# A change to a kernel

A Trainium2 kernel in raw Bass. Each change is traced through the code before it is run; then its result is given, and at the end why.

## The inputs

From the reference program:

~~~python
kernel_name = 'mk_gnn_preln_d2_gnn_r8_747c07'
~~~

The reference program's inputs, by name, type and shape:

~~~text
x: float32 [12500, 64]
src: int32 [200000]
dst: int32 [200000]
edge_attr_64: float32 [200000, 64]
L0_gnn_W_l: float32 [64, 256]
L0_gnn_b_l: float32 [256]
L0_gnn_W_r: float32 [64, 256]
L0_gnn_b_r: float32 [256]
L0_gnn_W_e: float32 [64, 256]
L0_gnn_att: float32 [4, 64]
L0_gnn_bias: float32 [64]
L0_gnn_gamma: float32 [64]
L0_gnn_beta: float32 [64]
L1_gnn_w_l: float32 [64, 64]
L1_gnn_w_r: float32 [64, 64]
L1_gnn_b: float32 [64]
~~~

## The kernel

This version passes the check below.

~~~python
import numpy as np
N, E, F, H = 12500, 200000, 64, 4
NB = 98
NP = NB * 128
NT = 1563
NS = 1664
G = 128
NIT = NS // G
NHALF = NS // 16
WC = 66
MC = H * WC
AC = 329
CH = NS * 128 // 32
BIGNEG = -1.0e30
def build(nc, x, src_t, dst_t, dfirst, ea, w_l, b_l, w_r, b_r, w_e, rep, bias, v_l, v_r, cst, trow, out):
    import concourse.bass as bass
    from concourse import mybir
    f32, bf16, i32 = mybir.dt.float32, mybir.dt.bfloat16, mybir.dt.int32
    ALU, ACT, AX = mybir.AluOpType, mybir.ActivationFunctionType, mybir.AxisListType
    ds = bass.ds
    V, A, P, Q, S = nc.vector, nc.scalar, nc.tensor, nc.gpsimd, nc.sync
    def sb(name, shape, dt=f32):
        return nc.alloc_sbuf_tensor(name, shape, dt).ap()
    def dram(name, shape, dt=f32):
        return nc.dram_tensor(name, shape, dt, kind="Internal").ap()
    BIG = sb("BIG", [128, 26000 + NS * 4])
    AL = sb("AL", [128, NS * 4])
    LM = BIG[:, 26000:26000 + NS * 4]
    X0, SCR = BIG[:, 0:NB * F], BIG[:, NB * F:2 * NB * F]
    def tab(k):
        return BIG[:, 12560 + k * NS:12560 + (k + 1) * NS]
    X = AL[:, 0:NB * F]
    C = sb("C", [128, 128 + 128 + 13 + 2])
    ident, iota, sidx, padm = C[:, 0:128], C[:, 128:256], C[:, 256:269], C[:, 269:270]
    pidx = C[:, 270:271]
    Wz = sb("Wz", [128, MC])
    Wzs = sb("Wzs", [128, MC])
    Wr = sb("Wr", [128, 2, MC])
    Wb = BIG[0:1, 32070:32070 + 2 * MC].rearrange("p (t c) -> p t c", c=MC)
    a8 = sb("a8", [128, MC])
    REP = sb("REP", [128, 256 + 192])
    W2 = sb("W2", [128, F])
    Wl2 = sb("Wl2", [128, 2, F])
    allone = sb("allone", [128, 128])
    ones = allone[0:1, :]
    zall = sb("zall", [128, 16, 2, F])
    zo = sb("zo", [128, 2, 256])
    tmp = sb("tmp", [128, MC])
    oh = sb("oh", [128, 4, 4, 128])
    mS = sb("mS", [128, 4, 16], i32)
    mR = sb("mR", [128, 4, 16])
    alq = sb("alq", [128, 2, 64])
    lmS = sb("lmS", [128, 4, 64])
    sm = sb("sm", [128, 17, NB])
    bT = sm.rearrange("p k b -> p (k b)")[0:1, 0:NS].bitcast(i32)
    sc2 = sb("sc2", [128, 3])
    rc = sb("rc", [128, NB])
    rb = sb("rb", [128, 12, AC])
    rbf_ = rb.rearrange("p s c -> p (s c)")
    rB = rbf_[:, 0:2048].bitcast(bf16).rearrange("p (h s e) -> p h s e", h=2, e=128)
    ohT = rbf_[:, 2048:3072].rearrange("p (q s n) -> p q s n", q=2, n=128)
    hw = rbf_[:, 0:2048].rearrange("p (g h f) -> p g h f", h=4, f=F)
    PS = nc.alloc_psum_tensor("PS", [128, 8, 512], f32).ap()
    hD = dram("hD", [NP, F])
    h2D = dram("h2D", [NP, F])
    keyD = dram("keyD", [1, NS * 128 + 2])
    metaS = dram("metaS", [NHALF + 2, 128, 16], i32)
    metaR = dram("metaR", [NHALF + 2, 128, 16])
    relD = dram("relD", [NHALF + 1, 16 * 128], bf16)
    tabD = dram("tabD", [3, NS], i32)
    zD = dram("zD", [NS // 4, 128, 8 * F])
    lmD = dram("lmD", [NHALF + 2, 128, 64])
    class Tick:
        def __init__(self, name):
            self.s, self.n = nc.alloc_semaphore(name), 0
        def on(self, ins, k=1):
            ins.then_inc(self.s, k)
            self.n += k
            return ins
        def wait(self, *engines):
            for e in engines:
                e.wait_ge(self.s, self.n)
    class Flow:
        def __init__(self, name):
            self.s, self.n, self.eng = nc.alloc_semaphore(name), 0, None
        def take(self, eng, k=1):
            assert self.eng in (None, eng)
            self.eng = eng
            self.n += k
            eng.wait_ge(self.s, self.n)
        def close(self):
            if self.n:
                self.eng.wait_ge(self.s, self.n).then_inc(self.s, -self.n)
            self.n, self.eng = 0, None
    def take1(eng, sem):
        eng.wait_ge(sem, 1).then_inc(sem, -1)
    def close(*flows):
        for f in flows:
            f.close()
    sv, sa, sp, sg = Tick("sv"), Tick("sa"), Tick("sp"), Tick("sg")
    nsem = [0]
    def dsem():
        nsem[0] += 1
        return Tick(f"d{nsem[0]}")
    def dma(eng, o, i, t):
        t.on(eng.dma_start(o, i), 16)
    def v(ins):
        sv.on(ins)
        sv.wait(V)
    def barrier():
        nc.all_engine_barrier()
    def bc(ap, shape):
        return ap.to_broadcast(shape)
    dW, dC, dX, dT = dsem(), dsem(), dsem(), dsem()
    X03, X3 = (t.rearrange("p (b f) -> p b f", f=F) for t in (X0, X))
    dF = tab(7)[0:1, 0:NT].bitcast(i32)
    dma(A, dF, dfirst, dT)
    TR = tab(8)[0:1, 0:NT]
    dma(S, TR, trow, dT)
    dma(A, C, cst, dC)
    dT.wait(S)
    dma(S, X03, x.rearrange("(b p) f -> p b f", p=128), dX)
    def by_head(t, rows):
        return t[rows, :].rearrange("p (h c) -> p h c", c=WC)
    Wz4 = by_head(Wz, slice(0, 128))
    Wr4 = Wr.rearrange("p t (h c) -> p t h c", c=WC)
    a84 = by_head(a8, slice(0, 128))
    Wb4 = Wb.rearrange("p t (h c) -> p t h c", c=WC)
    dma(S, REP, rep, dW)
    dma(S, Wz4[0:64, :, 0:F], w_l.rearrange("k (h f) -> k h f", f=F), dW)
    dma(S, Wz4[64:128, :, 0:F], w_e.rearrange("k (h f) -> k h f", f=F), dW)
    sg.on(Q.memset(Wr, 0.0))
    sg.wait(S)
    for t in range(2):
        dma(S, Wr4[64 * t:64 * t + 64, t, :, 0:F], w_r.rearrange("k (h f) -> k h f", f=F), dW)
    dma(S, Wb4[:, 0, :, 0:F], b_l.rearrange("(o h f) -> o h f", o=1, f=F), dW)
    dma(S, Wb4[:, 1, :, 0:F], b_r.rearrange("(o h f) -> o h f", o=1, f=F), dW)
    dma(S, W2[0:64, :], v_l, dW)
    dma(S, W2[64:128, :], v_r, dW)
    for h in range(H):
        dma(S, Wl2[(h % 2) * 64:(h % 2) * 64 + 64, h // 2, :], w_l[:, h * F:(h + 1) * F], dW)
    sg.on(Q.memset(allone, 1.0))
    ONE = tab(1)[:, 0:NT]
    sg.on(Q.memset(ONE, 1.0))
    sg.on(Q.memset(a84[:, :, 64:65], 1.0))
    sg.on(Q.memset(a84[:, :, 65:66], -1.0))
    pad = zall[0:1, 0, 0, 0:1]
    sg.on(Q.memset(pad, -5.0))
    dK = dsem()
    sg.wait(S)
    dma(S, keyD[:, 0:1], pad, dK)
    dma(S, keyD[:, NS * 128 + 1:NS * 128 + 2], pad, dK)
    TB, CMP = tab(0), tab(6)[:, 0:NT]
    dT.wait(V)
    dC.wait(V, P)
    prow, fbi = tab(9)[0:1, 0:NT], tab(10)[0:1, 0:NT].bitcast(i32)
    v(V.tensor_scalar(fbi, dF, 7, None, ALU.arith_shift_right))
    v(V.tensor_copy(prow, fbi))
    v(V.tensor_tensor(prow, prow, TR, ALU.add))
    v(V.memset(prow[:, 0:1], 0.0))
    sv.wait(P)
    sg.wait(P)
    for c in range(4):
        w = min(512, NT - 512 * c)
        sp.on(P.matmul(PS[:, c, 0:w], ones, prow[:, 512 * c:512 * c + w], start=True, stop=True))
    sp.wait(A)
    for c in range(4):
        w = min(512, NT - 512 * c)
        sa.on(A.copy(TB[:, 512 * c:512 * c + w], PS[:, c, 0:w]))
    sa.wait(V)
    sg.wait(V)
    cnt, bst, b128, eoff, bcl = (sm[:, i, 0:13] for i in range(11, 16))
    for k in range(13):
        v(V.scalar_tensor_tensor(CMP, TB[:, 0:NT], sidx[:, k:k + 1], ONE, ALU.is_le, ALU.mult, accum_out=cnt[:, k:k + 1]))
    v(V.tensor_scalar(cnt, cnt, -1.0, None, ALU.add))
    v(V.tensor_tensor(bst, sidx, cnt, ALU.subtract))
    v(V.tensor_scalar(b128, bst, 128.0, None, ALU.mult))
    v(V.tensor_scalar(bcl, bst, float(NB - 1), None, ALU.min))
    v(V.tensor_scalar(eoff, cnt, 128.0, None, ALU.mult))
    tI = sb("tI", [128, 3, 13], i32)
    v(V.tensor_copy(tI[:, 0, :], cnt))
    v(V.tensor_copy(tI[:, 1, :], bcl))
    v(V.tensor_copy(tI[:, 2, :], eoff))
    sv.wait(Q, S)
    dG, dB = dsem(), dsem()
    dI = tab(2).bitcast(i32).rearrange("p (k e) -> p k e", e=128)
    sI = tab(3).bitcast(i32).rearrange("p (k e) -> p k e", e=128)
    for k in range(13):
        for o, t in ((dI, dst_t), (sI, src_t)):
            dG.on(Q.indirect_dma_start(o[:, k, :], None, t,
                                       bass.IndirectOffsetOnAxis(tI[:, 0, k:k + 1], 0)), 16)
    with nc.allow_non_contiguous_dma(reason="two small tables, once"):
        for r in range(2):
            dma(S, tabD[r, :].rearrange("(k p) -> p k", p=128), tI[:, 1 + r, :], dB)
    dB.wait(S)
    halves = slice(0, NB // 2), slice(NB // 2, NB)
    def squared(to, frm):
        sv.wait(A)
        sa.on(A.activation(to, frm, ACT.Square))
        return sa.n
    def layernorm_relu(xin, hout, s3, t0, to, t):
        mean, var, rstd = sm[:, t0, :], sm[:, t0 + 1, :], sm[:, t0 + 2, :]
        to, full, there = to.rearrange("(b p) f -> p b f", p=128), [128, NB // 2, F], []
        for b in halves:
            v(V.tensor_reduce(mean[:, b], xin[:, b], AX.X, ALU.add))
            v(V.tensor_scalar(mean[:, b], mean[:, b], 1.0 / F, None, ALU.mult))
            v(V.tensor_tensor(hout[:, b], xin[:, b], bc(mean[:, b].unsqueeze(2), full), ALU.subtract))
            there.append(squared(s3[:, b], hout[:, b]))
        for k, b in enumerate(halves):
            V.wait_ge(sa.s, there[k])
            v(V.tensor_reduce(var[:, b], s3[:, b], AX.X, ALU.add))
            v(V.tensor_scalar(var[:, b], var[:, b], 1.0 / F, 1e-5, ALU.mult, ALU.add))
            sv.wait(A)
            sa.on(A.activation(var[:, b], var[:, b], ACT.Sqrt))
            there[k] = sa.n
        for k, b in enumerate(halves):
            V.wait_ge(sa.s, there[k])
            v(V.reciprocal(rstd[:, b], var[:, b]))
            v(V.scalar_tensor_tensor(hout[:, b], hout[:, b], 0.0, bc(rstd[:, b].unsqueeze(2), full), ALU.max, ALU.mult))
            sv.wait(S)
            dma(S, to[:, b], hout[:, b], t)
    dX.wait(V)
    H0 = AL[:, 0:NB * F]
    H03 = H0.rearrange("p (b f) -> p b f", f=F)
    dH = dsem()
    layernorm_relu(X03, H03, SCR.rearrange("p (b f) -> p b f", f=F), 8, hD, dH)
    dG.wait(V)
    RELf, SF, DFf, V1, V2 = tab(4), tab(5), tab(6), tab(7), tab(8)
    REL, DF = (t.rearrange("p (k e) -> p k e", e=128) for t in (RELf, DFf))
    v(V.tensor_copy(SF, tab(3).bitcast(i32)))
    v(V.tensor_copy(DFf, tab(2).bitcast(i32)))
    for k in range(13):
        sv.on(V.tensor_scalar(REL[:, k, :], DF[:, k, :], b128[:, k:k + 1], None, ALU.subtract))
    sv.wait(V, P)
    RB = BIG[:, 31200:31200 + NS // 2].bitcast(bf16)
    v(V.tensor_copy(RB, RELf))
    sv.wait(S)
    tI3, slot, past = sb("tI3", [128, 13], i32), sm[:, 6, 0:13], sm[:, 7, 0:13]
    v(V.tensor_scalar(tI3, tI[:, 0, :], 127, None, ALU.bitwise_and))
    v(V.tensor_copy(slot, tI3))
    v(V.tensor_scalar(past, slot, float(NB), float(NB * AC - F), ALU.is_ge, ALU.mult))
    v(V.scalar_tensor_tensor(slot, slot, float(AC), past, ALU.mult, ALU.subtract))
    v(V.tensor_copy(tI3, slot))
    sv.wait(S)
    with nc.allow_non_contiguous_dma(reason="a small table, once"):
        dma(S, tabD[2, :].rearrange("(k p) -> p k", p=128), tI3, dB)
    dM = dsem()
    dma(S, relD[0:NHALF].rearrange("(k a) (b e) -> (a b) k e", a=8, e=128), RB.rearrange("p (k e) -> p k e", e=128), dM)
    dma(S, relD[NHALF:NHALF + 1].rearrange("a (b e) -> (a b) e", e=128), RB[0:16, 0:128], dM)
    v(V.tensor_scalar(V1, RELf, 0.0, None, ALU.is_ge))
    v(V.scalar_tensor_tensor(V2, RELf, 127.0, V1, ALU.is_le, ALU.mult))
    v(V.scalar_tensor_tensor(V1, DFf, 1.0, V2, ALU.add, ALU.mult))
    v(V.tensor_scalar(V2, V1, -1.0, None, ALU.add))
    sv.wait(S)
    dma(S, keyD[:, 1:1 + NS * 128].rearrange("o (k p e) -> (o p) k e", p=128, e=128),
        V2.rearrange("p (k e) -> p k e", e=128), dK)
    MR, MS = tab(9), tab(10).bitcast(i32)
    for which, frm, to in ((0, RELf, MR), (1, SF, MS)):
        for k in range(13):
            bk = which * 4 + k // 4
            sp.on(P.transpose(PS[:, bk, (k % 4) * 128:(k % 4) * 128 + 128], frm[:, k * 128:k * 128 + 128], ident))
        sp.wait(V)
        for q in range(4):
            w = min(512, NS - 512 * q)
            sv.on(V.tensor_copy(to[:, 512 * q:512 * q + w], PS[:, which * 4 + q, 0:w]))
    sv.wait(S)
    MR3 = MR.rearrange("p (a c) -> p a c", c=16)
    dma(S, metaR[0:NHALF].rearrange("a p c -> p a c"), MR3, dM)
    dma(S, metaR[NHALF:NHALF + 2].rearrange("a p c -> p a c"), MR3[:, 0:2, :], dM)
    MS3 = MS.rearrange("p (a c) -> p a c", c=16)
    dma(S, metaS[0:NHALF].rearrange("a p c -> p a c"), MS3, dM)
    dma(S, metaS[NHALF:NHALF + 2].rearrange("a p c -> p a c"), MS3[:, 0:2, :], dM)
    dW.wait(V, P)
    sg.wait(V)
    lin = sm[:, 5, 0:4]
    prod = tmp[:, 0:256].rearrange("p (h f) -> p h f", f=F)
    attv = REP[:, 0:256].rearrange("p (h f) -> p h f", f=F)
    def extend(w4, n):
        v(V.tensor_tensor(prod[n], w4[:, :, 0:F], attv[n], ALU.mult))
        v(V.tensor_reduce(lin[n], prod[n], AX.X, ALU.add))
        v(V.tensor_scalar(w4[:, :, 64], lin[n], 0.2, None, ALU.mult))
        v(V.tensor_scalar(w4[:, :, 65], lin[n], -0.2, None, ALU.mult))
    v(V.tensor_scalar(a84[:, :, 0:F], attv, 0.8, None, ALU.mult))
    v(V.tensor_tensor(Wb4[:, 0, :, 0:F], Wb4[:, 0, :, 0:F], Wb4[:, 1, :, 0:F], ALU.add))
    extend(Wz4, slice(0, 128))
    for t in range(2):
        extend(Wr4[64 * t:64 * t + 64, t], slice(64 * t, 64 * t + 64))
    extend(Wb4[:, 0, :, :], slice(0, 1))
    v(V.tensor_copy(Wzs, Wz))
    v(V.tensor_tensor(Wzs[0:64, :], Wzs[0:64, :], Wr[0:64, 0, :], ALU.add))
    v(V.tensor_scalar(Wl2, Wl2, 0.25, None, ALU.mult))
    barrier()
    sp.on(P.matmul(PS[:, 0, 0:MC], ones, Wb[:, 0, :], start=True, stop=True))
    sp.wait(V)
    v(V.tensor_copy(tmp, PS[:, 0, 0:MC]))
    sv.wait(P)
    z4 = zo.rearrange("p t (u c) -> p (t u) c", c=128)
    at = {}
    for p in range(NB // 2 + 1):
        if p < NB // 2:
            if p >= 2:
                P.wait_ge(sa.s, at["copy", p - 2])
            sp.on(P.transpose(PS[:, p % 2, 0:128], H0[:, 128 * p:128 * p + 128], ident))
            if p >= 4:
                A.wait_ge(sp.s, at["mul", 2 * p - 7])
            sp.wait(A)
            sa.on(A.copy(z4[:, p % 4, :], PS[:, p % 2, 0:128]))
            at["copy", p] = sa.n
        if p >= 1:
            p -= 1
            P.wait_ge(sa.s, at["copy", p])
            for b in (2 * p, 2 * p + 1):
                if b >= 6:
                    P.wait_ge(sv.s, at["out", b - 6])
                m = PS[:, 2 + b % 6, 0:MC]
                sp.on(P.matmul(m, z4[:, p % 4, :], Wr[:, b % 2, :], start=True, stop=True))
                at["mul", b] = sp.n
                sp.wait(V)
                sv.on(V.tensor_tensor(BIG[:, b * MC:(b + 1) * MC], m, tmp, ALU.add))
                at["out", b] = sv.n
    sv.wait(S)
    dma(S, bT, tabD[0:1, :], dB)
    dB.wait(S, V, P)
    dM.wait(S)
    dK.wait(S)
    dH.wait(S, Q)
    barrier()
    def sems(name, n):
        return [nc.alloc_semaphore(f"{name}{i}") for i in range(n)]
    def flows(name, n):
        return [Flow(f"{name}{i}") for i in range(n)]
    NQ = G // 4
    hs = sems("hs", 8)
    assert [q.num for q in hs] == list(range(hs[0].num, hs[0].num + 8))
    es, st, ms, mr, mb, mf = flows("es", 4), flows("st", 4), flows("ms", 4), flows("mr", 4), flows("mb", 2), flows("mf", 2)
    gf, t_rdy, zo_rdy, oh_rdy, m_rdy, dv_done, go, fin = flows("p1_", 8)
    Q.inc_swdge_sem(hs, [64] * 8, mode="add")
    for q in st:
        S.sem_inc(q.s, 16)
    S.sem_inc(mf[1].s, 1)
    S.sem_inc(dv_done.s, 4)
    def load_src(row, slot):
        S.dma_start(mS[:, slot, :], metaS[row, :, :].rearrange("a p c -> (a p) c")).then_inc(ms[slot].s, 16)
    msf = Flow("msf")
    S.sem_inc(msf.s, 2)
    for half in range(2):
        load_src(ds(half, 1), half)
    barrier()
    def load_rel_turned(row, p):
        S.dma_start(rB[:, p, :, :].rearrange("p s e -> p (s e)"),
                    relD[row, :].rearrange("a c -> (a c)").partition_broadcast(128)).then_inc(mb[p].s, 16)
    class Table:
        made = {}
        def __init__(self, eng, tab, i, name, top):
            self.eng, self.tab, self.i, self.top = eng, tab, i, top
            if name not in self.made:
                self.made[name] = [eng.alloc_register(f"{name}{j}") for j in range(16)]
            self.regs = self.made[name]
        def __call__(self, j):
            if j % 16 == 0:
                self.eng.load(self.regs, self.tab[0:1, ds(self.i * G + j, 16)])
            return self.eng.snap(self.regs[j % 16], min_val=0, max_val=self.top)
    def ahead(eng, ap):
        eng.lower_ap(ap)
        return ap
    def load_rel(row, slot):
        S.dma_start(mR[:, slot, :], metaR[row, :, :].rearrange("a p c -> (a p) c")).then_inc(mr[slot].s, 16)
    def onehots(q):
        if q % 4 == 0:
            mrv.take(V)
        k = q % 4
        return V.tensor_tensor(oh[:, q % 4, :, :], bc(iota.unsqueeze(1), [128, 4, 128]),
                               bc(mR[:, (q // 4) % 4, 4 * k:4 * k + 4].unsqueeze(2), [128, 4, 128]), ALU.is_equal)
    def onehot(eng, q, k):
        j = 4 * (q % 4) + k
        return eng.tensor_scalar(oh[:, q % 4, k, :], iota, mR[:, (q // 4) % 4, j:j + 1], None, ALU.is_equal)
    def onehots_turned(q):
        p = (q // 4) % 2
        if q % 4 == 0:
            mb[p].take(V, 16)
        k = q % 4
        return V.tensor_scalar(ohT[:, q % 2, :, :], rB[:, p, 4 * k:4 * k + 4, :], pidx, None, ALU.is_equal)
    load_rel_turned(ds(0, 1), 0)
    for q in range(2):
        onehots_turned(q).then_inc(oh_rdy.s, 1)
    close(mb[0])
    with nc.Fori(0, NIT) as i:
        et = Table(S, tabD[1:2, :], i, "e", NT * 128 - 128)
        for j in range(G):
            if j % 16 == 12:
                half = j // 16
                msf.take(S)
                load_src(ds(i * (G // 16) + half + 2, 1), (half + 2) % 4)
                mf[(half + 1) % 2].take(S)
                load_rel_turned(ds(i * (G // 16) + half + 1, 1), (half + 1) % 2)
            if j % 4 == 0:
                st[(j // 4) % 4].take(S, 16)
                S.sem_inc(gf.s, 1)
            S.dma_start(zall[:, j % 16, 1, :], ea[ds(et(j), 128), :]).then_inc(es[(j // 4) % 4].s, 16)
        for j in range(G):
            q = j // 4
            if j % 16 == 0:
                Q.inc_swdge_sem(hs[q % 8:q % 8 + 4], [64] * 4, mode="sub")
                Q.sem_inc(go.s, 1)
                ms[(j // 16) % 4].take(Q, 16)
            if j % 4 == 0:
                gf.take(Q)
            Q.indirect_dma_start(zall[:, j % 16, 0, :], None, hD,
                                 bass.IndirectOffsetOnAxis(mS[:, (j // 16) % 4, j % 16:j % 16 + 1], 0)
                                 ).then_inc(hs[q % 8], 16)
        pt = Table(P, bT, i, "pb", NB - 1)
        def turn(p):
            for j in (2 * p, 2 * p + 1):
                if j % 16 == 0:
                    take1(P, go.s)
                if j % 4 == 0:
                    P.wait_ge(hs[(j // 4) % 8], 64)
                    es[(j // 4) % 4].take(P, 64)
                ins = P.transpose(PS[:, p % 2, (j % 2) * 128:(j % 2) * 128 + 128],
                                  zall[:, j % 16, :, :].rearrange("p t f -> p (t f)"), ident)
            ins.then_inc(t_rdy.s, 1)
        def products(j):
            xr = ahead(P, BIG[:, ds(pt(j) * MC, MC)])
            if j % 4 == 0:
                oh_rdy.take(P)
            dv_done.take(P)
            if j % 2 == 0:
                zo_rdy.take(P)
            m = PS[:, 2 + j % 4, 0:MC]
            P.matmul(m, zo[:, (j // 2) % 2, (j % 2) * 128:(j % 2) * 128 + 128], Wz, start=True, stop=False)
            P.matmul(m, ohT[:, (j // 4) % 2, j % 4, :], xr, start=False, stop=True).then_inc(m_rdy.s, 1)
        turn(0)
        for p in range(G // 2):
            if p + 1 < G // 2:
                turn(p + 1)
            products(2 * p)
            products(2 * p + 1)
        for p in range(G // 2):
            t_rdy.take(A)
            A.copy(zo[:, p % 2, :], PS[:, p % 2, 0:256]).then_inc(zo_rdy.s, 1)
            if p % 2 == 1:
                q = p // 2
                A.dma_start(zD[ds(i * NQ + q, 1), :, :].rearrange("a p c -> (a p) c"),
                            zall[:, 4 * (q % 4):4 * (q % 4) + 4, :, :].rearrange("p s t f -> p (s t f)")
                            ).then_inc(st[q % 4].s, 16)
        def keep_alpha(half):
            V.tensor_copy(AL[:, ds(i * (4 * G) + 64 * half, 64)], alq[:, half % 2, :])
        for j in range(G):
            m_rdy.take(V)
            if j % 4 == 3:
                onehots_turned(j // 4 + 2).then_inc(oh_rdy.s, 1)
            if j % 16 == 12:
                V.sem_inc(mf[(j // 16) % 2].s, 1)
            if j % 16 == 9 and j > 16:
                keep_alpha(j // 16 - 1)
            for h in range(H):
                m = PS[:, 2 + j % 4, h * WC:(h + 1) * WC]
                k = V.scalar_tensor_tensor(m, m, 0.0, a84[:, h, :], ALU.max, ALU.mult,
                                           accum_out=alq[:, (j // 16) % 2, 4 * (j % 16) + h:4 * (j % 16) + h + 1])
            k.then_inc(dv_done.s, 1)
            if j % 16 == 15:
                V.sem_inc(msf.s, 1)
        V.drain().then_inc(fin.s, 1)
        fin.take(V)
        keep_alpha(G // 16 - 1)
        close(*es, *st, *ms, *mb, *mf, msf, gf, t_rdy, zo_rdy, oh_rdy, m_rdy, dv_done, fin)
    barrier()
    for q in st + ms[0:2]:
        S.wait_ge(q.s, 16)
    D, Fl, AT = BIG[:, 0:CH + 2], BIG[:, 6660:6660 + CH + 1], BIG[:, 13320:13320 + CH]
    dD = dsem()
    kf = keyD[0, :]
    for h in range(4):
        rows = bass.AP(kf.tensor, 0, [[CH, 32], [1, CH + 2]])
        dma(S, D[h:128:4, :], rows, dD)
    AL4 = AL.rearrange("p (j c h) -> p c j h", c=52, h=4)
    v(V.tensor_copy(LM.rearrange("p (c j h) -> p c j h", j=32, h=4), AL4))
    sv.wait(P)
    def move(q, o, i):
        if q % 2:
            sa.on(A.copy(o, i))
        else:
            sv.on(V.tensor_copy(o, i))
    marks = []
    for q in range(13):
        if q >= 4:
            sv_n, sa_n = marks[q - 4]
            P.wait_ge(sv.s, sv_n)
            P.wait_ge(sa.s, sa_n)
        for r in range(4):
            sp.on(P.transpose(PS[:, q % 4, r * 128:r * 128 + 128], LM[:, (4 * q + r) * 128:(4 * q + r) * 128 + 128], ident))
        sp.wait(A if q % 2 else V)
        move(q, AT[:, q * 512:q * 512 + 512], PS[:, q % 4, :])
        marks.append((sv.n, sa.n))
    dD.wait(V)
    v(V.tensor_tensor(Fl, D[:, 1:CH + 2], D[:, 0:CH + 1], ALU.not_equal))
    v(V.tensor_scalar(Fl, Fl, BIGNEG, None, ALU.mult))
    sa.wait(V)
    B = D[:, 0:CH]
    ini = sc2[:, 0:1]
    row = zall.rearrange("p s a f -> p (s a f)")
    eR, fR, cR = row[0:1, 0:128], row[0:1, 128:256], row[0:1, 256:384]
    def segmented_max(out, data, flags, backwards):
        def d(ap):
            return ap[:, ::-1] if backwards else ap
        last = out[:, 0:1] if backwards else out[:, CH - 1:CH]
        keep = sc2[:, 1:3]
        v(V.tensor_copy(keep[:, 1:2], flags[:, 0:1]))
        v(V.tensor_reduce(keep[:, 1:2], flags, AX.X, ALU.min))
        v(V.tensor_tensor_scan(d(out), d(flags), d(data), BIGNEG, ALU.add, ALU.max))
        v(V.tensor_copy(keep[:, 0:1], last))
        sv.wait(P)
        for c in range(2):
            sp.on(P.matmul(PS[0:1, 4, c * 128:c * 128 + 128], keep[:, c:c + 1], ident, start=True, stop=True))
        sp.wait(V)
        v(V.tensor_copy(row[0:1, 0:256], PS[0:1, 4, 0:256]))
        v(V.memset(cR, BIGNEG))
        e3, f3, c3 = (t.rearrange("p (j h) -> p h j", h=4) for t in (eR, fR, cR))
        for h in range(4):
            if backwards:
                o, a, b = c3[:, h, 0:31][:, ::-1], f3[:, h, 1:32][:, ::-1], e3[:, h, 1:32][:, ::-1]
            else:
                o, a, b = c3[:, h, 1:32], f3[:, h, 0:31], e3[:, h, 0:31]
            v(V.tensor_tensor_scan(o, a, b, BIGNEG, ALU.add, ALU.max))
        sv.wait(P)
        sp.on(P.matmul(PS[:, 5, 0:1], cR, ones[0:1, 0:1], start=True, stop=True))
        sp.wait(V)
        v(V.tensor_copy(ini, PS[:, 5, 0:1]))
        v(V.tensor_tensor_scan(d(out), d(flags), d(data), ini, ALU.add, ALU.max))
    FWD = AL
    segmented_max(FWD, AT, Fl[:, 0:CH], False)
    segmented_max(B, FWD, Fl[:, 1:CH + 1], True)
    v(V.tensor_tensor(AT, AT, B, ALU.subtract))
    sv.wait(A)
    sa.on(A.activation(AT, AT, ACT.Exp))
    ex_rdy = sa.n
    v(V.scalar_tensor_tensor(FWD, Fl[:, 1:CH + 1], 0.0, B, ALU.is_lt, ALU.mult))
    sv.wait(P, Q)
    sg.on(Q.memset(BIG[:, 0:13320], 0.0))
    sg.on(Q.memset(BIG[:, 20000:26000], 0.0))
    sg.on(Q.memset(rb[:, :, 264:265], 1.0))
    marks = []
    dL = dsem()
    LM4 = LM.rearrange("p (j c h) -> p c j h", c=52, h=4)
    LM3 = LM.rearrange("p (a c) -> p a c", c=64)
    for q in range(26):
        frm, to = (FWD, LM4) if q < 13 else (AT, AL4)
        k = q % 13
        if q == 13:
            P.wait_ge(sa.s, ex_rdy)
            sv.wait(S)
            sa.wait(S)
            dma(S, lmD[0:NHALF].rearrange("a p c -> p a c"), LM3, dL)
            dma(S, lmD[NHALF:NHALF + 2].rearrange("a p c -> p a c"), LM3[:, 0:2, :], dL)
        if q >= 4:
            sv_n, sa_n = marks[q - 4]
            P.wait_ge(sv.s, sv_n)
            P.wait_ge(sa.s, sa_n)
        for r in range(4):
            c = 4 * k + r
            sp.on(P.transpose(PS[:, q % 4, r * 128:r * 128 + 128], frm[:, c * 128:c * 128 + 128], ident))
        sp.wait(A if q % 2 else V)
        move(q, to[:, 4 * k:4 * k + 4, :, :], PS[:, q % 4, :].rearrange("p (c j h) -> p c j h", c=4, h=4))
        marks.append((sv.n, sa.n))
    sv.wait(P, V)
    sa.wait(V)
    sp.wait(V)
    v(V.memset(BIG[:, 13320:20000], 0.0))
    dL.wait(Q, S)
    sg.on(Q.memset(BIG[:, 26000:32300], 0.0))
    sg.wait(P)
    hb = zall.rearrange("p (q s) t f -> p q s t f", s=4)
    hq, ml = flows("hq", 4), flows("ml", 4)
    o2_rdy, hx, hz, x_rdy, px_rdy, ag_rdy, rbf, hbf, c2_acc, lm_st, mrf, mrv, mrq = flows("p2_", 13)
    def load_maxima(row, slot):
        S.dma_start(lmS[:, slot, :], lmD[row, :, :].rearrange("a p c -> (a p) c")).then_inc(ml[slot].s, 16)
    S.sem_inc(mrf.s, 2)
    for half in range(2):
        load_rel(ds(half, 1), half)
        load_maxima(ds(half, 1), half)
        mr[half].take(S, 16)
    S.sem_inc(mrv.s, 2)
    S.sem_inc(mrq.s, 2)
    S.sem_inc(hbf.s, 4)
    S.sem_inc(rbf.s, 3)
    S.sem_inc(c2_acc.s, 1)
    close(*mr[0:2])
    barrier()
    mrv.take(V)
    for q in range(2):
        for k in range(1, 4):
            onehot(V, q, k).then_inc(o2_rdy.s, 1)
    close(mrv)
    with nc.Fori(0, NIT) as i:
        for q in range(NQ):
            half, k = q // 4, q % 4
            ahead2, slot = ds(i * (G // 16) + half + 2, 1), (half + 2) % 4
            if k == 1:
                mrf.take(S)
                load_rel(ahead2, slot)
                load_maxima(ahead2, slot)
            if k == 3:
                mr[slot].take(S, 16)
                S.sem_inc(mrv.s, 1)
                S.sem_inc(mrq.s, 1)
            hbf.take(S)
            S.dma_start(hb[:, q % 4, :, :, :].rearrange("p s t f -> p (s t f)"),
                        zD[ds(i * NQ + q, 1), :, :].rearrange("a p c -> (a p) c")).then_inc(hq[q % 4].s, 16)
        for q in range(NQ):
            k = q % 4
            alq4 = ahead(A, AL[:, ds(i * (4 * G) + 16 * q, 16)].rearrange("p (s h) -> p s h", h=4))
            rbf.take(A, {0: 2, 2: 0}.get(q, 1))
            r = rb[:, 4 * (q % 3):4 * (q % 3) + 4, :]
            A.copy(r[:, :, 256:260], alq4).then_inc(hx.s, 1)
            if k == 0:
                ml[(q // 4) % 4].take(A, 16)
            A.copy(r[:, :, 260:264], lmS[:, (q // 4) % 4, 16 * k:16 * k + 16].rearrange("p (s h) -> p s h", h=4)
                   ).then_inc(lm_st.s, 1)
            hq[k].take(A, 16)
            A.copy(r[:, :, 265:329], hb[:, k, :, 1, :]).then_inc(hz.s, 1)
            lm_st.take(A)
            for n in range(4):
                ins = A.activation(r[:, n, 192:256], hb[:, k, n, 0, :], ACT.Copy, scale=r[:, n, 259:260])
            ins.then_inc(x_rdy.s, 1)
        for q in range(NQ):
            if q % 4 == 0:
                mrq.take(Q)
            hx.take(Q)
            onehot(Q, q, 0)
            hz.take(Q)
            r = rb[:, 4 * (q % 3):4 * (q % 3) + 4, :]
            Q.tensor_tensor(r[:, :, 0:192].rearrange("p s (h f) -> p s h f", f=F),
                            bc(hb[:, q % 4, :, 0, :].unsqueeze(2), [128, 4, 3, F]),
                            bc(r[:, :, 256:259].unsqueeze(3), [128, 4, 3, F]), ALU.mult).then_inc(px_rdy.s, 1)
        for j in range(G):
            if j % 4 == 0:
                x_rdy.take(P)
                px_rdy.take(P)
            if j % 4 != 1:
                o2_rdy.take(P)
            P.matmul(PS[:, j % 8, 0:AC], oh[:, (j // 4) % 4, j % 4, :], rb[:, 4 * ((j // 4) % 3) + j % 4, :],
                     start=True, stop=True).then_inc(ag_rdy.s, 1)
        vt = Table(V, bT, i, "wb", NB - 1)
        for j in range(G):
            a = ahead(V, BIG[:, ds(vt(j) * AC, AC)])
            if j % 4 == 3:
                ag_rdy.take(V)
                V.sem_inc(rbf.s, 1)
                V.sem_inc(hbf.s, 1)
                c2_acc.take(V)
            else:
                c2_acc.take(V)
                ag_rdy.take(V)
            V.tensor_tensor(a, a, PS[:, j % 8, 0:AC], ALU.add).then_inc(c2_acc.s, 1)
            if j % 16 == 9:
                mrv.take(V)
            if j % 4 > 0:
                onehot(V, j // 4 + 2, j % 4).then_inc(o2_rdy.s, 1)
            if j % 16 == 15:
                V.sem_inc(mrf.s, 1)
        close(*hq, *ml, *mr, mrf, mrv, mrq, hz, o2_rdy, hx, x_rdy, px_rdy, ag_rdy, rbf, hbf, c2_acc, lm_st)
    for half in range(2):
        S.wait_ge(ml[half].s, 16)
    S.sem_inc(mrv.s, 1)
    barrier()
    ACC = BIG[:, 0:NB * AC].rearrange("p (b c) -> p b c", c=AC)
    es3 = ACC[:, :, 265:329]
    den, Mx, ct = ACC[:, :, 256:260], ACC[:, :, 260:264], ACC[:, :, 264]
    SM = sm
    ac1 = SM[:, 1, :]
    def sm4(k):
        return SM[:, k:k + 4, :].rearrange("p k b -> p (k b)").rearrange("p (b h) -> p b h", h=4)
    as4, w4 = sm4(2), sm4(6)
    v(V.tensor_scalar(rc, ct, 1.0, None, ALU.max))
    v(V.reciprocal(rc, rc))
    v(V.tensor_scalar(ac1, ct, 1.0, -1.0, ALU.min, ALU.add))
    v(V.tensor_scalar(ac1, ac1, -BIGNEG, None, ALU.mult))
    v(V.tensor_tensor(Mx, Mx, bc(ac1.unsqueeze(2), [128, NB, 4]), ALU.add))
    GB = 7
    NG = NB // GB
    zg = AL[:, 0:2 * GB * 128].rearrange("p (t g c) -> p t g c", t=2, c=128)
    hDv = hD.rearrange("(b p) f -> p b f", p=128)
    dZ = [dsem(), dsem()]
    at = {}
    def self_loop_inputs(g):
        t, bs = g % 2, slice(g * GB, (g + 1) * GB)
        if g >= 2:
            S.wait_ge(sp.s, at["turn", (g - 1) * GB - 1])
            V.wait_ge(sp.s, at["turn", (g - 1) * GB - 1])
        dma(S, zg[:, t, :, 0:F], hDv[:, bs, :], dZ[t])
        sv.on(V.tensor_tensor(zg[:, t, :, F:128], es3[:, bs, :], bc(rc[:, bs].unsqueeze(2), [128, GB, F]), ALU.mult))
        at["in", g] = sv.n, dZ[t].n
    Wbd, w5 = AL[0:5 * GB, 2000:2000 + GB * F], AL[:, 2500:2500 + 5 * NB]
    w53 = w5.rearrange("p (b c) -> p b c", c=5)
    dWb = dsem()
    sg.on(Q.memset(Wbd, 0.0))
    sg.wait(S)
    for u in range(GB):
        dma(S, Wbd[5 * u:5 * u + 4, u * F:(u + 1) * F], b_l.rearrange("(h f) -> h f", f=F), dWb)
        dma(S, Wbd[5 * u + 4:5 * u + 5, u * F:(u + 1) * F], bias.rearrange("(o f) -> o f", o=1), dWb)
    dI2, oh_flat = dsem(), oh.rearrange("p q s n -> p (q s n)")
    sI2 = oh_flat[:, 0:NS].bitcast(i32)
    dma(S, sI2.rearrange("p (k e) -> p k e", e=128), src_t.rearrange("(k p) e -> p k e", p=128), dI2)
    self_loop_inputs(0)
    for b in range(NB + 1):
        if b < NB:
            g, u = b // GB, b % GB
            if u == 0:
                if g + 1 < NG:
                    self_loop_inputs(g + 1)
                P.wait_ge(sv.s, at["in", g][0])
                P.wait_ge(dZ[g % 2].s, at["in", g][1])
            if b >= 2:
                P.wait_ge(sa.s, at["copy", b - 2])
            sp.on(P.transpose(PS[:, b % 2, 0:128], zg[:, g % 2, u, :], ident))
            at["turn", b] = sp.n
            if b >= 4:
                A.wait_ge(sp.s, at["mul", b - 4])
            sp.wait(A)
            sa.on(A.copy(z4[:, b % 4, :], PS[:, b % 2, 0:128]))
            at["copy", b] = sa.n
        if b >= 1:
            b -= 1
            m = PS[:, 2 + b % 6, 0:MC]
            if b >= 6:
                P.wait_ge(sv.s, at["sum", b - 6])
            P.wait_ge(sa.s, at["copy", b])
            sp.on(P.matmul(m, z4[:, b % 4, :], Wzs, start=True, stop=True))
            at["mul", b] = sp.n
            sp.wait(V)
            v(V.tensor_tensor(m, m, tmp, ALU.add))
            for h in range(H):
                w = slice(h * WC, (h + 1) * WC)
                k = V.scalar_tensor_tensor(m[:, w], m[:, w], 0.0, a84[:, h, :], ALU.max, ALU.mult,
                                           accum_out=as4[:, b, h:h + 1])
            sv.on(k)
            at["sum", b] = sv.n
    sv.wait(V)
    v(V.tensor_tensor(w4, Mx, as4, ALU.max))
    v(V.tensor_tensor(Mx, Mx, w4, ALU.subtract))
    v(V.tensor_tensor(as4, as4, w4, ALU.subtract))
    sv.wait(A)
    sa.on(A.activation(Mx, Mx, ACT.Exp))
    sa.on(A.activation(as4, as4, ACT.Exp))
    sa.wait(V)
    v(V.tensor_tensor(den, den, Mx, ALU.mult))
    v(V.tensor_tensor(den, den, as4, ALU.add))
    v(V.tensor_scalar(w4, den, 1e-16, None, ALU.add))
    v(V.reciprocal(w4, w4))
    v(V.tensor_tensor(Mx, Mx, w4, ALU.mult))
    v(V.tensor_tensor(as4, as4, w4, ALU.mult))
    v(V.tensor_tensor(w53[:, :, 0:4], den, w4, ALU.mult))
    v(V.memset(w53[:, :, 4:5], 4.0))
    dWb.wait(V)
    v(V.tensor_scalar(Wbd, Wbd, 0.25, None, ALU.mult))
    ow = Mx
    Y3 = ACC[:, :, 0:F]
    sv.wait(P, Q, S)
    at = {}
    def own_inputs(g):
        t = g % 2
        if g >= 2:
            S.wait_ge(sg.s, at["own", (g - 1) * GB - 1])
        dma(S, zg[:, t, :, 0:F], hDv[:, g * GB:(g + 1) * GB, :], dZ[t])
        at["in", g] = dZ[t].n
    own_inputs(0)
    aT = zall.rearrange("p s a f -> p (s a f)")[:, 0:1024].rearrange("p (t c) -> p t c", c=256)
    a5 = zall.rearrange("p s a f -> p (s a f)")[0:5 * GB, 1024:1280].rearrange("p (t c) -> p t c", c=128)
    for b in range(NB + 3):
        if b < NB:
            g, u = b // GB, b % GB
            if u == 0:
                if g + 1 < NG:
                    own_inputs(g + 1)
                Q.wait_ge(dZ[g % 2].s, at["in", g])
                if g >= 2:
                    P.wait_ge(sa.s, at["copy5", g - 2])
                sp.on(P.transpose(PS[0:5 * GB, 2 + g % 2, 0:128], w5[:, 5 * GB * g:5 * GB * (g + 1)], ident))
                if g >= 2:
                    A.wait_ge(sp.s, at["mul", (g - 1) * GB - 1])
                sp.wait(A)
                sa.on(A.copy(a5[:, g % 2, :], PS[0:5 * GB, 2 + g % 2, 0:128]))
                at["copy5", g] = sa.n
            if b >= 8:
                Q.wait_ge(sv.s, at["agg", b - 8])
            sg.on(Q.tensor_tensor(hw[:, b % 8], bc(zg[:, g % 2, u, 0:F].unsqueeze(1), [128, 4, F]),
                                  bc(as4[:, b, :].unsqueeze(2), [128, 4, F]), ALU.mult))
            at["own", b] = sg.n
            a = ACC[:, b, 0:256]
            a4 = a.rearrange("p (h f) -> p h f", f=F)
            v(V.tensor_tensor(a4, a4, bc(ow[:, b, :].unsqueeze(2), [128, H, F]), ALU.mult))
            V.wait_ge(sg.s, at["own", b])
            sv.on(V.tensor_tensor(a, a, hw[:, b % 8].rearrange("p h f -> p (h f)"), ALU.add))
            at["agg", b] = sv.n
            k = b % 2
            if b >= 2:
                P.wait_ge(sa.s, at["copy", b - 2])
            P.wait_ge(sv.s, at["agg", b])
            P.transpose(PS[:, k, 0:128], ACC[:, b, 0:128], ident)
            sp.on(P.transpose(PS[:, k, 128:256], ACC[:, b, 128:256], ident))
            at["turn", b] = sp.n
            if b >= 4:
                A.wait_ge(sp.s, at["mul", b - 4])
            A.wait_ge(sp.s, at["turn", b])
            sa.on(A.copy(aT[:, b % 4, :], PS[:, k, 0:256]))
            at["copy", b] = sa.n
        if 1 <= b <= NB:
            c = b - 1
            g, u = c // GB, c % GB
            k, yg = c % 4, PS[:, 4 + g % 4, 0:GB * F]
            y = yg[:, u * F:(u + 1) * F]
            if u == 0:
                if g >= 4:
                    P.wait_ge(sv.s, at["out", g - 4])
                P.wait_ge(sa.s, at["copy5", g])
                P.matmul(yg, a5[:, g % 2, :], Wbd, start=True, stop=False)
            P.wait_ge(sa.s, at["copy", c])
            P.matmul(y, aT[:, k, 0:128], Wl2[:, 0, :], start=False, stop=False)
            sp.on(P.matmul(y, aT[:, k, 128:256], Wl2[:, 1, :], start=False, stop=u == GB - 1))
            at["mul", c] = sp.n
        if b >= 3 and (b - 3) % GB == GB - 1:
            g = (b - 3) // GB
            V.wait_ge(sp.s, at["mul", b - 3])
            sv.on(V.tensor_copy(Y3[:, g * GB:(g + 1) * GB, :],
                                PS[:, 4 + g % 4, 0:GB * F].rearrange("p (b f) -> p b f", f=F)))
            at["out", g] = sv.n
    sv.wait(V)
    sa.wait(V)
    barrier()
    dma(S, X3, x.rearrange("(b p) f -> p b f", p=128), dX)
    YC3, SQ3, Z2 = ACC[:, :, 64:128], ACC[:, :, 128:192], ACC[:, :, 192:320]
    H23 = Z2[:, :, F:128]
    sg.on(Q.memset(Z2[:, :, 0:F], 0.0))
    gam, bet, b1 = REP[:, 256:320], REP[:, 320:384], REP[:, 384:448]
    part, mu, sc = rb[:, 0, 0:2 * F].rearrange("p (k f) -> p k f", f=F), rb[:, 1, 0:F], rb[:, 2, 0:F]
    def total(t3, to, scale, there=(0, 0)):
        for k, b in enumerate(halves):
            V.wait_ge(sa.s, there[k])
            v(V.tensor_reduce(part[:, k], t3[:, b].rearrange("p b f -> p f b"), AX.X, ALU.add))
            sv.wait(P)
            sp.on(P.matmul(PS[:, 0, 0:F], allone, part[:, k], start=k == 0, stop=k == 1))
        sp.wait(V)
        v(V.tensor_scalar(to, PS[:, 0, 0:F], scale, None, ALU.mult))
    def whole(ap, n=NB):
        return bc(ap.unsqueeze(1), [128, n, F])
    v(V.tensor_scalar(Y3[:, NB - 1, :], Y3[:, NB - 1, :], padm, None, ALU.mult))
    total(Y3, mu, 1.0 / N)
    there = []
    for b in halves:
        v(V.tensor_tensor(YC3[:, b], Y3[:, b], whole(mu, NB // 2), ALU.subtract))
        if b.stop == NB:
            v(V.tensor_scalar(YC3[:, NB - 1, :], YC3[:, NB - 1, :], padm, None, ALU.mult))
        there.append(squared(SQ3[:, b], YC3[:, b]))
    total(SQ3, sc, 1.0 / N, there)
    v(V.tensor_scalar(sc, sc, 1e-5, None, ALU.add))
    sv.wait(A)
    sa.on(A.activation(sc, sc, ACT.Sqrt))
    sa.wait(V)
    sT = rbf_[:, 1024:1024 + NS].bitcast(i32)
    sF2 = zall.rearrange("p s a f -> p (s a f)")[:, 0:NS]
    dI2.wait(A)
    sa.on(A.copy(sF2, sI2))
    sa.wait(P)
    for k in range(13):
        sp.on(P.transpose(PS[:, 4 + k // 4, (k % 4) * 128:(k % 4) * 128 + 128], sF2[:, k * 128:k * 128 + 128], ident))
    sp.wait(A)
    for q in range(4):
        w = min(512, NS - 512 * q)
        sa.on(A.copy(sT[:, 512 * q:512 * q + w], PS[:, 4 + q, 0:w]))
    v(V.reciprocal(sc, sc))
    v(V.tensor_tensor(sc, sc, gam, ALU.mult))
    v(V.tensor_tensor(YC3, YC3, whole(sc), ALU.mult))
    v(V.tensor_tensor(YC3, YC3, whole(bet), ALU.add))
    dX.wait(V)
    v(V.scalar_tensor_tensor(X3, YC3, 0.0, X3, ALU.max, ALU.add))
    dH2 = dsem()
    layernorm_relu(X3, H23, SQ3, 8, h2D, dH2)
    dma(S, bT, tabD[0:1, :], dB)
    dB.wait(V)
    sg.wait(V)
    dH2.wait(S, Q)
    g1 = sems("g1", 16)
    assert [q.num for q in g1] == list(range(g1[0].num, g1[0].num + 16))
    for k in (0, 8):
        Q.inc_swdge_sem(g1[k:k + 8], [64] * 8, mode="add")
    gf, o3_rdy, a3_rdy, c3_acc, go3, s3f, s3_rdy = flows("p3_", 7)
    S.sem_inc(gf.s, 7)
    S.sem_inc(s3f.s, 4)
    S.sem_inc(c3_acc.s, 1)
    sa.wait(Q)
    barrier()
    def pass3(i, gathers):
        for half in range(G // 16):
            mrf.take(S)
            load_rel(ds(i * (G // 16) + half + 2, 1), (half + 2) % 4)
            mr[(half + 2) % 4].take(S, 16)
            S.sem_inc(mrv.s, 1)
        for half in range(0, (gathers + 15) // 16):
            s3f.take(A)
            A.copy(mS[:, half % 4, :], sT[:, ds(i * G + 16 * half, 16)]).then_inc(s3_rdy.s, 1)
        for j in range(gathers):
            q = j // 4
            if j % 16 == 0:
                Q.inc_swdge_sem(g1[q % 16:q % 16 + 4], [64] * 4, mode="sub")
                Q.sem_inc(go3.s, 1)
                s3_rdy.take(Q)
            if j % 4 == 0:
                gf.take(Q)
            Q.indirect_dma_start(ACC[:, j % NB, j // NB * F:j // NB * F + F], None, h2D,
                                 bass.IndirectOffsetOnAxis(mS[:, (j // 16) % 4, j % 16:j % 16 + 1], 0)
                                 ).then_inc(g1[q % 16], 16)
        pt = Table(P, tabD[2:3, :], i, "sl", NB * AC - F)
        for j in range(G):
            rows = ahead(P, BIG[:, ds(pt(j), F)])
            if j < gathers:
                if j % 16 == 0:
                    take1(P, go3.s)
                if j % 4 == 0:
                    P.wait_ge(g1[(j // 4) % 16], 64)
            if j % 4 == 0:
                o3_rdy.take(P)
            P.matmul(PS[:, j % 8, 0:F], oh[:, (j // 4) % 4, j % 4, :], rows, start=True, stop=True).then_inc(a3_rdy.s, 1)
        vt = Table(V, bT, i, "ub", NB - 1)
        onehots(0).then_inc(o3_rdy.s, 1)
        for j in range(G):
            if j % 4 == 0 and j // 4 + 1 < NQ:
                onehots(j // 4 + 1).then_inc(o3_rdy.s, 1)
            a = ahead(V, BIG[:, 192:192 + NB * AC][:, ds(vt(j) * AC, F)])
            c3_acc.take(V)
            a3_rdy.take(V)
            V.tensor_tensor(a, a, PS[:, j % 8, 0:F], ALU.add).then_inc(c3_acc.s, 1)
            if j % 4 == 3:
                V.sem_inc(gf.s, 1)
            if j % 16 == 15:
                V.sem_inc(mrf.s, 1)
                V.sem_inc(s3f.s, 1)
        close(*mr, mrf, mrv, s3f, s3_rdy, gf, o3_rdy, a3_rdy, c3_acc, go3)
    with nc.Fori(0, NIT - 1) as i:
        pass3(i, G)
    pass3(NIT - 1, (NT - (NIT - 1) * G + 3) // 4 * 4)
    barrier()
    v(V.tensor_tensor(Z2[:, :, 0:F], Z2[:, :, 0:F], bc(rc.unsqueeze(2), [128, NB, F]), ALU.mult))
    v(V.tensor_tensor(X3, X3, whole(b1), ALU.add))
    sv.wait(P)
    at = {}
    dO = dsem()
    outv = out.rearrange("(b p) f -> p b f", p=128)
    for b in range(NB + 1):
        if b < NB:
            if b >= 2:
                P.wait_ge(sa.s, at["copy", b - 2])
            sp.on(P.transpose(PS[:, b % 2, 0:128], Z2[:, b, :], ident))
            if b >= 4:
                A.wait_ge(sp.s, at["mul", b - 4])
            sp.wait(A)
            sa.on(A.copy(z4[:, b % 4, :], PS[:, b % 2, 0:128]))
            at["copy", b] = sa.n
        if b >= 1:
            b -= 1
            P.wait_ge(sa.s, at["copy", b])
            if b >= 6:
                P.wait_ge(sv.s, at["out", b - 6])
            sp.on(P.matmul(PS[:, 2 + b % 6, 0:F], z4[:, b % 4, :], W2, start=True, stop=True))
            at["mul", b] = sp.n
            sp.wait(V)
            sv.on(V.tensor_tensor(X3[:, b, :], X3[:, b, :], PS[:, 2 + b % 6, 0:F], ALU.add))
            at["out", b] = sv.n
            if b % 14 == 13:
                sv.wait(S)
                dma(S, outv[:, b - 13:b + 1, :], X3[:, b - 13:b + 1, :], dO)
    dO.wait(S)
def kernel(**inputs):
    import concourse.bacc as bacc
    from concourse import mybir
    from concourse.bass_utils import run_bass_kernel_spmd
    a = {k: np.asarray(t) for k, t in inputs.items()}
    src, dst = a["src"], a["dst"]
    more = NT * 128 - E
    arrays = {
        "x": np.concatenate([a["x"], np.zeros((NP - N, F), np.float32)]),
        "src_t": np.concatenate([src, np.zeros(NS * 128 - E, np.int32)]).reshape(NS, 128),
        "dst_t": np.concatenate([dst, np.full(more, -(1 << 20), np.int32)]).reshape(NT, 128),
        "dfirst": np.ascontiguousarray(dst[::128]).reshape(1, NT),
        "ea": np.concatenate([a["edge_attr_64"], np.zeros((more, F), np.float32)]),
        "w_l": a["L0_gnn_W_l"], "b_l": a["L0_gnn_b_l"], "w_r": a["L0_gnn_W_r"], "b_r": a["L0_gnn_b_r"],
        "w_e": a["L0_gnn_W_e"],
        "rep": np.tile(np.concatenate([a["L0_gnn_att"].reshape(-1), a["L0_gnn_gamma"], a["L0_gnn_beta"],
                                       a["L1_gnn_b"]])[None, :], (128, 1)),
        "bias": a["L0_gnn_bias"],
        "v_l": np.ascontiguousarray(a["L1_gnn_w_l"].T), "v_r": np.ascontiguousarray(a["L1_gnn_w_r"].T),
    }
    p = np.arange(128)
    arrays["cst"] = np.concatenate([np.eye(128), np.tile(p[None, :], (128, 1)), p[:, None] + 128 * np.arange(13)[None, :],
                                    (p < N - (NB - 1) * 128)[:, None], p[:, None]], axis=1).astype(np.float32)
    arrays["trow"] = np.arange(NT, dtype=np.float32).reshape(1, NT)
    arrays = {k: np.ascontiguousarray(t) for k, t in arrays.items()}
    nc = bacc.Bacc("TRN2", target_bir_lowering=False, num_devices=1)
    aps = [nc.dram_tensor(k, t.shape, mybir.dt.from_np(t.dtype), kind="ExternalInput").ap() for k, t in arrays.items()]
    out = nc.dram_tensor("out", (NP, F), mybir.dt.float32, kind="ExternalOutput").ap()
    build(nc, *aps, out)
    r = run_bass_kernel_spmd(nc, [arrays], core_ids=[0])
    return r.results[0]["out"][:N]
~~~

## The check

Each version is built for the chip and then run in the instruction-level simulator with its race detector on. The run must end, and the outputs must be finite and agree with the reference within bounds. A version can fail by a data race, a semaphore race, a deadlock, NaN or inf, wrong values, a read of memory that it has not written, or a refusal by the build. The simulator fills memory that was never written with NaN and refuses most reads of bytes that still belong to an earlier tile. The race detector takes semaphore waits and drains, with what follows from them, as order. Queue order serves between TensorE's matmuls and transposes, except in the row-tile case below; on another engine it does not order a compute instruction's write after an earlier compute instruction's read, whatever the distance. It also counts as data races, when nothing orders them, two engines on one PSUM bank and 32-partition quadrant, reads included; two matmuls from different row tiles of one tiling mode into one bank and quadrant; and two Pool instructions in which different Q7 cores both read or both write the same 16 partitions, the cores being counted from each operand's start partition. A wait on an engine's compute instruction covers its earlier compute instructions. Most reads of SBUF or PSUM bytes last written under another tensor's name are refused, padding included.

## Change 1, to the kernel above

~~~diff
--- before.py
+++ after.py
@@ -289,6 +289,9 @@
     v(V.tensor_copy(Wzs, Wz))
     v(V.tensor_tensor(Wzs[0:64, :], Wzs[0:64, :], Wr[0:64, 0, :], ALU.add))
     v(V.tensor_scalar(Wl2, Wl2, 0.25, None, ALU.mult))
+    sv.wait(S)
+    dB.wait(S)
+    dma(S, bT, tabD[0:1, :], dB)
     barrier()
     sp.on(P.matmul(PS[:, 0, 0:MC], ones, Wb[:, 0, :], start=True, stop=True))
     sp.wait(V)
@@ -318,8 +321,6 @@
                 sp.wait(V)
                 sv.on(V.tensor_tensor(BIG[:, b * MC:(b + 1) * MC], m, tmp, ALU.add))
                 at["out", b] = sv.n
-    sv.wait(S)
-    dma(S, bT, tabD[0:1, :], dB)
     dB.wait(S, V, P)
     dM.wait(S)
     dK.wait(S)
@@ -381,6 +382,10 @@
         k = q % 4
         return V.tensor_scalar(ohT[:, q % 2, :, :], rB[:, p, 4 * k:4 * k + 4, :], pidx, None, ALU.is_equal)
     load_rel_turned(ds(0, 1), 0)
+    D, dD = BIG[:, 25998:25998 + CH + 2], dsem()
+    kf = keyD[0, :]
+    for h in range(4):
+        dma(S, D[h:128:4, :], bass.AP(kf.tensor, 0, [[CH, 32], [1, CH + 2]]), dD)
     for q in range(2):
         onehots_turned(q).then_inc(oh_rdy.s, 1)
     close(mb[0])
@@ -467,14 +472,10 @@
     barrier()
     for q in st + ms[0:2]:
         S.wait_ge(q.s, 16)
-    D, Fl, AT = BIG[:, 0:CH + 2], BIG[:, 6660:6660 + CH + 1], BIG[:, 13320:13320 + CH]
-    dD = dsem()
-    kf = keyD[0, :]
-    for h in range(4):
-        rows = bass.AP(kf.tensor, 0, [[CH, 32], [1, CH + 2]])
-        dma(S, D[h:128:4, :], rows, dD)
+    Fl, AT = BIG[:, 6660:6660 + CH + 1], BIG[:, 13320:13320 + CH]
     AL4 = AL.rearrange("p (j c h) -> p c j h", c=52, h=4)
-    v(V.tensor_copy(LM.rearrange("p (c j h) -> p c j h", j=32, h=4), AL4))
+    CP = BIG[:, 0:CH]
+    v(V.tensor_copy(CP.rearrange("p (c j h) -> p c j h", j=32, h=4), AL4))
     sv.wait(P)
     def move(q, o, i):
         if q % 2:
@@ -488,7 +489,7 @@
             P.wait_ge(sv.s, sv_n)
             P.wait_ge(sa.s, sa_n)
         for r in range(4):
-            sp.on(P.transpose(PS[:, q % 4, r * 128:r * 128 + 128], LM[:, (4 * q + r) * 128:(4 * q + r) * 128 + 128], ident))
+            sp.on(P.transpose(PS[:, q % 4, r * 128:r * 128 + 128], CP[:, (4 * q + r) * 128:(4 * q + r) * 128 + 128], ident))
         sp.wait(A if q % 2 else V)
         move(q, AT[:, q * 512:q * 512 + 512], PS[:, q % 4, :])
         marks.append((sv.n, sa.n))
@@ -889,6 +890,7 @@
     S.sem_inc(c3_acc.s, 1)
     sa.wait(Q)
     barrier()
+    v(V.tensor_tensor(X3, X3, whole(b1), ALU.add))
     def pass3(i, gathers):
         for half in range(G // 16):
             mrf.take(S)
@@ -940,7 +942,6 @@
     pass3(NIT - 1, (NT - (NIT - 1) * G + 3) // 4 * 4)
     barrier()
     v(V.tensor_tensor(Z2[:, :, 0:F], Z2[:, :, 0:F], bc(rc.unsqueeze(2), [128, NB, F]), ALU.mult))
-    v(V.tensor_tensor(X3, X3, whole(b1), ALU.add))
     sv.wait(P)
     at = {}
     dO = dsem()
~~~

### Trace

1. The hunks in order.
 - Hunk 1: after the `Wl2` scale it adds `sv.wait(S)`, `dB.wait(S)` and the load of `bT` from `tabD[0]` on `dB`.
 - Hunk 2: it drops the later `sv.wait(S)` and that load; `dB.wait(S, V, P)` stays.
 - Hunk 3: `D` becomes `BIG[:, 25998:25998+CH+2]`, and its four DMAs from `keyD` are issued on S before loop 1, on `dD`.
 - Hunk 4: the old `D` and its DMAs go; `Fl` and `AT` stay; the permuted copy of `AL` goes to `CP = BIG[:, 0:CH]`, not `LM`.
 - Hunk 5: the transposes read `CP`.
 - Hunks 6 and 7: `X3 += b1` moves from after pass 3 to before it.

2. The early `bT`. It is `sm` flattened, partition 0, columns 0..1663 of 17*98 = 1666, so it covers nearly every row of `sm`. Does anything still use `sm` there? Earlier users are `cnt..bcl` (rows 11..15), `slot`/`past` (6, 7), layernorm statistics (8..10) and `lin` (5). All are V instructions except the `Sqrt` on A, which V waited for through `V.wait_ge(sa.s, there[k])`. `extend` is the last user, and its instructions go through `v`. The new `sv.wait(S)` covers them. From the new load to loop 1 the code never uses `sm`.

3. The count on `dB`. `tabD[0]` and `tabD[1]` bring 32, and `dB.wait(S)` took that; `tabD[2]` brings 48. The new wait is for 48 with nothing else in flight, then the load makes 64, and `dB.wait(S, V, P)` asks for 64. No DMA from another wait can fill 48 early. Nothing on the way to 48 waits on S, so no cycle arises. P's register loads of `bT` in loop 1 follow the wait at 64.

4. The removed `sv.wait(S)`. It also put V's last `tensor_tensor(BIG[:, b * MC:...], m, tmp)` before S entered the barrier. P in loop 1 reads those rows as `xr` and writes banks 2..5, while before the barrier P waited only for `at["out", b - 6]`; outputs 92..97 have no explicit wait left. Is the barrier enough? An all-engine barrier is a drain and wait over the five engines, and drains count as order. The code elsewhere needs this: `keep_alpha(G // 16 - 1)` has no increment, and its `AL` columns are read after the next barrier by `tensor_copy(..., AL4)`. So the barrier after `dH.wait(S, Q)` holds V's outputs before P.

5. `D`'s place. CH = 1664*128/32 = 6656, so `D` spans 25998..32655, and `BIG` has 26000+6656 = 32656 columns: an exact fit. Loop 1's `xr` reaches at most 97*264+264 = 25872. So the DMA in flight during the loop touches no byte that P reads.

6. What was in 25998..32655 before the DMA? Tab 8 (25872..27535) held `V2`, read by the `keyD` store; tabs 9 and 10 (27536..30863) held `MR` and `MS`; `RB` is 31200..32031; `Wb` is 32070..32597. The DMA readers are on `dK` and `dM`, which S waits for in full. `Wb` is read by the one bias matmul, which V waits for before copying `tmp`. A barrier follows all of these, then the `D` DMAs.

7. The source. `keyD` is written by three `dK` DMAs, the two pads and the body, and `dK.wait(S)` comes first. The rows run to 31*6656+6658 = 212994 = NS*128+2, in bounds. Destinations `D[h:128:4, :]` for h = 0..3 are disjoint and fill all 128 partitions. `dD` reaches 64, and the surviving `dD.wait(V)` stands before the first read of `D`. `dD` is allocated after `hs` and before `g1`, so both consecutive-number asserts hold.

8. `CP`. V writes 0..6655 after loop 1. The old readers of those bytes are loop 1's matmuls; V took `m_rdy` for each, and the barrier follows. `sv.wait(P)` precedes the transposes, which read 52 blocks of 128 = 6656 columns. `Fl` starts at 6660 and `AT` ends at 19975, so neither meets `CP` or `D`. Under the old code `CP`'s bytes held `D`, then `B`; neither is there now.

9. `B = D[:, 0:CH]` now lies at 25998..32653, over `LM` (26000..32655). Does `LM` get written while `B` is wanted? `B`'s last readers are `tensor_tensor(AT, AT, B, subtract)` and the `scalar_tensor_tensor(FWD, ..., B, ...)`, both through `v`. Then comes `sv.wait(P, Q)`. The moves into `LM4` on V follow `v`; those on A follow `sp.wait(A)` on transposes that P issued after that wait. `D` itself is read only for `Fl`, before the backward scan writes `B`. The 26 moves rewrite all of `LM` before the `lmD` DMAs.

10. Pool memsets. `BIG[:, 20000:26000]` covers columns 25998 and 25999, `B`'s first two; Q waits on `sv` after `B`'s last read. `BIG[:, 0:13320]` covers `CP` and `Fl`. P's reads of `CP` precede the matmuls in `segmented_max`, V waits on those by `sp.wait(V)`, and Q waits on V. `26000:32300` still waits on `dL`. The zeroed union 0..32299 contains the accumulator's 98*329 = 32242 columns.

11. `X3 += b1`. `X3` is `AL[:, 0:6272]`. `layernorm_relu(X3, H23, SQ3, ...)` reads it on V only, and the DMA to `h2D` reads `H23`, so the second layer is unaffected. Pass 3 uses `mS`, `mR`, `oh`, `ACC`, `bT`, `sT` and `PS`, none in `AL`; `b1` in `REP` is not rewritten. The `v` wait closes the add, and the final loop adds the product and stores. The sum is the same, in the same order: X3, b1, product.

12. Operands: the adds read SBUF operands starting at partition 0, the copy goes SBUF to SBUF, and the DMAs keep their old form. No new allocation appears except a renamed semaphore's earlier birth.

13. Weighing. No fault was found. The riskiest access is `D`'s DMA running under loop 1, closed by `xr` ending at 25872, by `dK.wait(S)` and `dM.wait(S)` before, and by `dD.wait(V)` after. Next is the removed `sv.wait(S)`, closed by the draining barrier. The forecast is a pass.

Verdict before the run: it passes the check (chance of passing: 91 in 100).

### Result

The version failed with a data race.

~~~text
RaceCondition: Single-core race (core 0)
WRITE(zall) without proper synchronization with prior op READ(zall) that updates st0 to 144, but this WRITE only waited on st0 >= 128 since its last clear or decrement (1536 increments before that are not counted). The prior op is SDMA packets on HWDGE queue of Activation (qActDynamicHW) engines 0,1,2,3,4,5,6,7,8,9,10,11,12,13,14,15 (#414 on engine 0).
Prior Instruction I-4816 : ACT DMACopy out=[dt.float32@zD_set:R[Activation_tmp_4814][[512, 128], [1, 512]], R64[Activation_bcreg1_lo:Activation_bcreg1_hi]] in=[dt.float32@zall_set:[[2048, 128], [1, 512]], R64[Activation_bcreg1_lo:Activation_bcreg1_hi]] queue=qActDynamicHW mode=Copy oob_is_err=True cce_op=AluOpType.bypass single_packet=False ant_dge_precooked=True  update:S[st0]+=16
Current Instruction I-5772 : DVE TensorCopy wait:S[sp]>=232 out=[dt.float32@zall_set:[[2048, 1], [1, 256]]] in=[dt.float32@PS_set+2048:[[4096, 1], [1, 256]]]  update:S[sv]++1
~~~

## Trying a fix

The message says that V's `tensor_copy(row[0:1, 0:256], ...)` in `segmented_max` may overwrite `zall` while A's last `zD` store from slots 0..3 still reads it. On `st[0]` an iteration starts at 16 and adds eight stores of 16, hence 144. S takes 8*16 = 128, so `close` asks for 128 and does not cover the eighth store. The 1536 are twelve earlier iterations. Only `S.wait_ge(q.s, 16)`, after the barrier, covers it. Before the change, S issued the `D` DMAs after that wait and `dD.wait(V)` carried the order to V. Hunk 3 moved the DMAs before loop 1, so `dD` no longer carries it. V needs its own wait. Placed after the barrier, it follows S's decrement. Moving S's list before the barrier could let its `ms` waits meet counts that Q has yet to subtract.

~~~diff
--- before.py
+++ after.py
@@ -473,4 +473,6 @@
     for q in st + ms[0:2]:
         S.wait_ge(q.s, 16)
+    for q in st:
+        V.wait_ge(q.s, 16)
     Fl, AT = BIG[:, 6660:6660 + CH + 1], BIG[:, 13320:13320 + CH]
     AL4 = AL.rearrange("p (j c h) -> p c j h", c=52, h=4)
~~~

After `close` each `st` semaphore ends at 16 only when its eighth store has landed, so V's new waits order both the copy into `row` and the memset of `cR` behind the stores. Nobody decrements `st` afterwards, so the waits cannot starve. The early `D` and `bT` loads keep their places. What else S's late `dD` edge carried was the pair of `ms` loads, whose bytes V does not write there. A hidden second fault is the main risk. Chance of passing: 92 in 100.

The patched version passed the check.

The run confirms that V lacked an order behind the `zD` stores; the patched version was not run on a chip. It cures the fault, with more order than needed. `row` is written in columns 0 to 383 of `zall`, which only `st[0]` guards, and after the `CP` copy, which reads no `zall`. That copy and V's moves into `AT` can no longer overlap the last stores. Both early loads stay.

## Why change 1 failed

Only a DMA's full completion count shows that the whole transfer is done, as the Trainium skill's DMA page states. The rule that decides the case follows: where nothing else shows the DMA complete, a compute engine may overwrite the DMA's source only behind a wait for that count, its own or another engine's with an order from that wait to it. A barrier that drains the engines does not supply that count for a DMA on A's HWDGE queue.

In the passing kernel the order reached V through S: S waited for the leftover 16, then issued the four `D` DMAs, and `dD.wait(V)` stood before `segmented_max`. A chip has no such order in the failing version either, but the intervening copies and transposes may outlast the store (not run), so real damage is unclear.

The trace in hindsight. Step 7 is true but stopped short: it treated "the surviving `dD.wait(V)`" only as protection for the data in `D`. No step listed what hunk 4's removed DMAs carried from the S waits directly above them. Step 4 asked that of the wait which hunk 2 removed. Step 13 repeated `dD.wait(V)` as a closing line.

The printed code shows it: the credit in `S.sem_inc(q.s, 16)` leaves one store per `st` semaphore that `close` does not wait for, and `row = zall.rearrange(...)`, followed to its first write, gives the pair.

Step 9 has a false statement, harmless here: only the first 13 of the 26 moves write `LM`, the `lmD` DMAs are issued at q = 13, and the other 13 moves write `AL`. Step 12 calls the semaphore of `dD` renamed, but `dsem` gives it the same name, `d10`, in both versions.

To carry over. When a DMA is hoisted above a wait on its issuing engine, check which later readers of its semaphore relied on it to learn of that wait. Count any flow started with credit for the transfer still outstanding after its close.
